# A change to a kernel

A Trainium2 kernel in raw Bass. Each change is traced through the code before it is run; then its result is given, and at the end why.

## The inputs

From the reference program:

~~~python
kernel_name = 'mk_gnn_resnorm_d1_gnn_r64_184bc8'
_drawn_inputs = setup_inputs
def setup_inputs(seed: int=0):
    np.random.seed(seed)
    _w = jnp.asarray
    def _rec_inputs():
        import jax
        import jax.numpy as jnp
        _gk = jax.random.key(seed)
        x = -0.0003713 + 1 * jax.random.normal(jax.random.fold_in(_gk, 1), (50000, 256), jnp.float32)
        src = jax.random.randint(jax.random.fold_in(_gk, 2), (25000,), 0, 50000, jnp.int32)
        dst = jnp.minimum((50000 * jax.random.uniform(jax.random.fold_in(_gk, 3), (25000,)) ** 2.0).astype(jnp.int32), 49999)
        _o = jnp.argsort(dst, stable=True)
        src = src[_o]
        dst = dst[_o]
        return (x, src, dst)
    x, src, dst = _rec_inputs()
    def _L0_gnn_setup():
        import jax, jax.numpy as jnp
        import numpy as np
        N = 50000
        E = 500000
        D = 256
        key = jax.random.key(seed)
        ks = jax.random.split(key, 12)
        s = 0.02
        x = jax.random.normal(ks[0], (N, D), dtype=jnp.float32)
        edge_index = jax.random.randint(ks[1], (2, E), 0, N, dtype=jnp.int64)
        W1 = jax.random.normal(ks[2], (D, 2 * D), dtype=jnp.float32) * s
        b1 = jax.random.normal(ks[3], (D,), dtype=jnp.float32) * s
        W2 = jax.random.normal(ks[4], (D, D), dtype=jnp.float32) * s
        b2 = jax.random.normal(ks[5], (D,), dtype=jnp.float32) * s
        w_ih = jax.random.normal(ks[6], (3 * D, D), dtype=jnp.float32) * s
        w_hh = jax.random.normal(ks[7], (3 * D, D), dtype=jnp.float32) * s
        b_ih = jax.random.normal(ks[8], (3 * D,), dtype=jnp.float32) * s
        b_hh = jax.random.normal(ks[9], (3 * D,), dtype=jnp.float32) * s
        gamma = jnp.ones((D,), dtype=jnp.float32)
        beta = jnp.zeros((D,), dtype=jnp.float32)
        return {'x': x, 'edge_index': edge_index, 'W1': W1, 'b1': b1, 'W2': W2, 'b2': b2, 'w_ih': w_ih, 'w_hh': w_hh, 'b_ih': b_ih, 'b_hh': b_hh, 'gamma': gamma, 'beta': beta}
    _L0_gnn_all = _L0_gnn_setup()
    _L0_gnn_in = {k: v for k, v in _L0_gnn_all.items() if k in ('W1', 'b1', 'W2', 'b2', 'w_ih', 'w_hh', 'b_ih', 'b_hh', 'gamma', 'beta')}
    del _L0_gnn_all
    return {'x': x, 'src': src, 'dst': dst, 'L0_gnn_W1': _L0_gnn_in['W1'], 'L0_gnn_b1': _L0_gnn_in['b1'], 'L0_gnn_W2': _L0_gnn_in['W2'], 'L0_gnn_b2': _L0_gnn_in['b2'], 'L0_gnn_w_ih': _L0_gnn_in['w_ih'], 'L0_gnn_w_hh': _L0_gnn_in['w_hh'], 'L0_gnn_b_ih': _L0_gnn_in['b_ih'], 'L0_gnn_b_hh': _L0_gnn_in['b_hh'], 'L0_gnn_gamma': _L0_gnn_in['gamma'], 'L0_gnn_beta': _L0_gnn_in['beta']}
def setup_inputs(seed=0):
    import zlib
    import numpy as np
    out = dict(_drawn_inputs(seed))
    spreads = {'L0_gnn_gamma': (1.0, 0.2), 'L0_gnn_beta': (0.0, 0.1)}
    factors = {'L0_gnn_W1': 7.12,
     'L0_gnn_b1': 8.0,
     'L0_gnn_W2': 6.92,
     'L0_gnn_b2': 8.0,
     'L0_gnn_w_ih': 6.696,
     'L0_gnn_b_ih': 5.35,
     'L0_gnn_b_hh': 8.0}
    for name, (base, spread) in spreads.items():
        noise = np.random.default_rng([zlib.crc32(name.encode()), seed]).standard_normal(out[name].shape)
        drawn = base * np.exp(spread * noise) if base else spread * noise
        out[name] = jnp.asarray(drawn.astype(out[name].dtype))
    for name, factor in factors.items():
        out[name] = (out[name] * factor).astype(out[name].dtype)
    return out
~~~

## The kernel

This version passes the check below. Parts that the changes do not touch are left out, as marked.

~~~python
from contextlib import ExitStack
import numpy as np
import concourse.bass as bass
from concourse import mybir
P = 128
D = 256
KC = D // P
G3 = 3 * D
NODES = 50000
EDGES = 25000
BLOCKS = 392
PAIRS = BLOCKS // 2
NODES_PAD = BLOCKS * P
TILES = 196
EDGES_PAD = TILES * P
QUAD = 4
SPAN = QUAD * P
LAG = 2 * QUAD
QU = 4
# ... lines 20 to 28 stand in the diff
EMPTY = float(1 << 20)
T_LOW = 8
CODE_EXP = 127 + 10 - 24
EPS_LN = 1e-5
EPS_CNT = 1e-8
C_IDENT, C_FROM, C_IOTA = 0, P, 2 * P
C_BLOCK = 3 * P
C_CODE = C_BLOCK + BLOCKS
C_PART = C_CODE + TILES
C_SLOT = C_PART + 1
C_ALL = C_SLOT + P
def constants():
    c = np.zeros((P, C_ALL), np.float32)
# ... lines 42 to 51 left out
def gnn_layer(nc, x, xt, src, dst, w1t, b1, w2, b2, wiht, whht, bih, bhh, gamma, beta, consts, out):
    f32, f32r, i32 = mybir.dt.float32, mybir.dt.float32r, mybir.dt.int32
    fp16 = mybir.dt.float16
    ACT, ALU = mybir.ActivationFunctionType, mybir.AluOpType
    ctx = ExitStack()
    with ctx:
        def sb(name, shape, dt=f32, until=ctx):
            return until.enter_context(nc.sbuf_tensor(name, shape, dt))
        def sem(name):
            return ctx.enter_context(nc.semaphore(name))
        def sems(name, n):
            return [sem(f"{name}{i}") for i in range(n)]
        messages = nc.dram_tensor("messages", [EDGES_PAD, ROW], f32, kind="Internal").ap()
        sums = [nc.dram_tensor(f"sums{h}", [PAIRS * P, ROW], f32, kind="Internal").ap() for h in range(2)]
        tile_blocks = nc.dram_tensor("tile_blocks", [TILES, P], fp16, kind="Internal").ap()
        counts = nc.dram_tensor("counts", [2, BLOCKS * P], f32, kind="Internal").ap()
        cst = sb("cst", [P, C_ALL])
        ident = cst[:, C_IDENT:C_IDENT + P]
        from_here, every, iota = (sb(n, [P, P], fp16) for n in ("from_here", "every", "iota"))
        slots = sb("slots", [P, P], fp16)
        blocks = sb("blocks", [P, BLOCKS], fp16)
        iota1 = sb("iota1", [P, P])
        srci, dsti = sb("srci", [P, TILES], i32), sb("dsti", [P, TILES], i32)
        blkf, locf, ranks = (sb(n, [P, TILES]) for n in ("blkf", "locf", "ranks"))
        slot_row = sb("slot_row", [P, BLOCKS], i32)
        slot_used = sb("slot_used", [P, BLOCKS])
        rcount = sb("rcount", [P, BLOCKS])
        whh = sb("whh", [P, KC, G3])
        wxh, wxl = sb("wxh", [P, KC, G3], f32r), sb("wxl", [P, KC, G3], f32r)
        bias_hn = sb("bias_hn", [P, D], f32r)
        bias_rows = sb("bias_rows", [P, ROW], f32r)
        ones = sb("ones", [P, P], f32r)
        gammab, betab = sb("gammab", [P, D]), sb("betab", [P, 2 * D])
# ... lines 85 to 90 stand in the diff
        before, put = sb("before", [P, ROW], f32r, until=early), sb("put", [P, ROW], f32r, until=early)
        total = sb("total", [P, 2, G3], until=early)
        bias_c, bias_gate = sb("bias_c", [P, G3], until=early), sb("bias_gate", [P, G3], until=early)
        edges_of, at_least_1 = sb("edges_of", [P, BLOCKS], until=early), sb("at_least_1", [P, BLOCKS], until=early)
        count_rows = sb("count_rows", [P, 4, 2, P], until=early)
        slot_bits, slot_parts = sb("slot_bits", [P, 3, BLOCKS], i32, until=early), sb("slot_parts", [P, 4, BLOCKS], until=early)
        eh, el = (sb(n, [P, 2, 2 * KC, SPAN], f32r, until=early) for n in ("eh", "el"))
        sil = sb("sil", [P, KC, SPAN], until=early)
        w1h, w1l = (sb(n, [P, 2 * KC, D], f32r, until=early) for n in ("w1h", "w1l"))
        xsrc, xdst = (sb(n, [P, XE, D], until=early) for n in ("xsrc", "xdst"))
        silh, sill = (sb(n, [P, 2, KC, SPAN], f32r, until=early) for n in ("silh", "sill"))
        wsh, wsl = sb("wsh", [P, KC, G3], f32r, until=early), sb("wsl", [P, KC, G3], f32r, until=early)
        b1s = sb("b1s", [P, KC], until=early)
        src_now, dst_now = sb("src_now", [P, 2, XE], i32, until=early), sb("dst_now", [P, 2, XE], i32, until=early)
        ohb, oha = sb("ohb", [P, 2, BLOCKS], fp16, until=early), sb("oha", [P, 2, P], fp16, until=early)
        ohl = sb("ohl", [P, 2, P], fp16, until=early)
# ... lines 107 to 112 stand in the diff
        w2s, b2s = sb("w2s", [P, KC, D], until=setup), sb("b2s", [P, KC], until=setup)
        b2b = sb("b2b", [P, KC, P], until=setup)
        wih = sb("wih", [P, KC, G3], until=setup)
        parity, place, pairi, loci = (sb(n, [P, TILES], i32, until=setup) for n in ("parity", "place", "pairi", "loci"))
        blkt = sb("blkt", [P, 2, P], fp16, until=setup)
        pairf, parityf = sb("pairf", [P, TILES], until=setup), sb("parityf", [P, TILES], until=setup)
        setup.close()
        msg = sb("msg", [P, EU, ROW], f32r, until=early)
        early.close()
        xs, xts = sb("xs", [P, QU, 2 * D]), sb("xts", [P, QU, 2 * D])
# ... lines 123 to 129 stand in the diff
        xh, xl = sb("xh", [P, QU, D], f32r), sb("xl", [P, QU, D], f32r)
        st1, ag1 = sb("st1", [P, QU, 2, 6]), sb("ag1", [P, QU, 2, 2])
        usum, nm2, sq2 = (sb(n, [P, QU, 2]) for n in ("usum", "nm2", "sq2"))
        ve1, ve2, rs1, rs2, nmr = (sb(n, [P, QU, 2]) for n in ("ve1", "ve2", "rs1", "rs2", "nmr"))
        uu, yy = sb("uu", [P, QU, 2 * D]), sb("yy", [P, QU, 2 * D])
        pn = [ctx.enter_context(nc.psum_tensor(f"banks{i}", [P, 2, 2, 512], f32)) for i in range(2)]
        pe_t, p_cum = pn[0][:, 0, 0, :], pn[0][:, 0, 1, :]
        p_tab, p_cnt = pn[0][:, 1, 0, :], pn[0][:, 1, 1, :]
        p_hid, p_g = pn[1][:, 0, :, :], pn[1][:, 1, :, :]
        ld_e, ld_c, ld_w1, ld_w = sem("ld_e"), sem("ld_c"), sem("ld_w1"), sem("ld_w")
        idx_ready, w1_hi, w1_ready = sem("idx_ready"), sem("w1_hi"), sem("w1_ready")
        wx_hi, wx_lo = sem("wx_hi"), sem("wx_lo")
        b2_ready, wc_mm, wc_hi, wc_lo = sem("b2_ready"), sem("wc_mm"), sem("wc_hi"), sem("wc_lo")
        rb_mm, rb_cp, rb_step, rb_ready = sem("rb_mm"), sem("rb_cp"), sem("rb_step"), sem("rb_ready")
        cn_ready, cn_mm, cn_cp, cn_put = sem("cn_ready"), sem("cn_mm"), sem("cn_cp"), sem("cn_put")
        idx_now = sem("idx_now")
        got_src, got_dst, e_stored = sems("got_src", XE), sems("got_dst", XE), sems("e_stored", EU)
        e_xt, e_hi, e_lo = sem("e_xt"), sem("e_hi"), sem("e_lo")
        e_hid, e_sil, e_sh, e_sl = sems("e_hid", KC), sems("e_sil", KC), sems("e_sh", KC), sems("e_sl", KC)
        e_g, e_gh, e_gl, e_loc = sems("e_g", 2), sems("e_gh", 2), sems("e_gl", 2), sem("e_loc")
        e_oh, e_cum, e_rank, e_one, e_tab = (sem(n) for n in ("e_oh", "e_cum", "e_rank", "e_one", "e_tab"))
        bt_mm, bt_cp, bt_put, e_later, e_slot = sem("bt_mm"), sem("bt_cp"), sem("bt_put"), sem("e_later"), sem("e_slot")
# ... lines 152 to 158 stand in the diff
        v_idx, v_got, v_one, v_sum, v_prev = (sem(n) for n in ("v_idx", "v_got", "v_one", "v_sum", "v_prev"))
# ... lines 160 to 166 stand in the diff
            if not isinstance(value, int) or value > 0:
                eng.wait_ge(s, value)
        def need_apart(eng, passed, s, value):
            need(eng, s, value)
            eng.sem_inc(passed)
        def slot(g, u):
            return g * 8 + u
# ... lines 174 to 177 left out
        def has_tile(g, u):
            return not isinstance(g, int) or 0 <= slot(g, u) < TILES
        def has_quad(g, u):
            return not isinstance(g, int) or 0 <= quad(g, u) < TILES // QUAD
        EDGE_SLOTS = TILES + LAG
        EDGE_HEAD = 12
        def edge_slots(eng, part, first=0, also=None):
            for n in range(first, EDGE_HEAD):
# ... lines 186 to 195 left out
        def nth(q, u):
            return (q if isinstance(q, int) else q - u) // QU + (0 if isinstance(q, int) else u // QU)
        def duo(q, u):
            return q // 2 + 1 if isinstance(q, int) else (q - u) // 2 + u // 2 + 1
        def node_turns(eng, parts, first, last):
            def step(q, u):
                for part, lag in parts:
                    if not isinstance(q, int) or 0 <= q + lag < PAIRS:
                        part(q + lag, (u + lag) % QU)
            head = QU * (-(min(lag for _, lag in parts) // QU) + 1)
            tail = PAIRS - QU * -(-max(lag for _, lag in parts) // QU)
            for q in range(first, head):
                step(q, q % QU)
            with eng.Fori(head // QU, tail // QU) as g:
                for u in range(QU):
                    step(g * QU + u, u)
            for q in range(tail, PAIRS + last):
                step(q, q % QU)
# ... lines 214 to 223 left out
        def _(sp):
            sp.dma_start(srci[:, :], src.rearrange("(p t) -> p t", p=P)).then_inc(ld_e, 16)
            sp.dma_start(dsti[:, :], dst.rearrange("(p t) -> p t", p=P)).then_inc(ld_e, 16)
            sp.dma_start(cst[:, :], consts).then_inc(ld_c, 16)
# ... lines 228 to 247 left out
            def load_near(g, u):
                if u % QUAD == 0 and has_quad(*ago(g, u, -QUAD)):
# ... lines 250 to 252 left out
                    sp.dma_start(near[:, side, :], rows.to_broadcast([P, SPAN])).then_inc(got_near[side], 16)
            def store_messages(g, u):
                g, u = ago(g, u, LAG)
                if has_tile(g, u):
# ... lines 257 to 259 left out
                    sp.wait_ge(e_loc, t + 1)
                    sp.dma_start(messages[bass.ds(t * P, P), :], msg[:, u % EU, :].bitcast(f32))\
                        .then_inc(e_stored[u % EU], 16)
# ... lines 263 to 270 left out
            with sp.If(n_levels > 1):
                sp.wait_ge(cn_put, 16 * len(CHUNKS))
                sp.sem_inc(v_cn)
                sp.wait_ge(v_zero, 4)
                for c in range(len(CHUNKS)):
                    store_counts(sp, c)
                with sp.Fori(0, PAIRS) as q:
                    for h in range(2):
                        sp.wait_ge(v_init, q * 2 + (h + 1))
                        sp.dma_start(sums[h][bass.ds(q * P, P), :], put[:, :].bitcast(f32)).then_inc(v_put, 16)
                        need_apart(sp, sp_passed, v_put, q * 32 + (16 * h + 16))
                sp.wait_ge(cn_put, 32 * len(CHUNKS))
                with sp.Fori(0, n_levels) as lv:
                    with sp.Fori(0, PAIRS) as q:
                        for h in range(2):
                            n = lv * BLOCKS + q * 2 + h
                            sp.dma_start(before[:, :].bitcast(f32), sums[h][bass.ds(q * P, P), :]).then_inc(v_prev, 16)
                            need_apart(sp, sp_passed, v_add, n + 1)
                            sp.dma_start(sums[h][bass.ds(q * P, P), :], put[:, :].bitcast(f32)).then_inc(v_put, 16)
                            need_apart(sp, sp_passed, v_put, n * 16 + 16 * (BLOCKS + 1))
# ... lines 291 to 299 stand in the diff
                need(sp, S["n_mm"], q - QU + 1)
                sp.dma_start(xts[:, u, :], xt[bass.ds(q * P, P), :]).then_inc(got_xt[u], 16)
            def load_rows(q, u):
                need(sp, S["n_diff"], q - QU + 1)
                need(sp, S["n_xb"], q - QU + 1)
                sp.dma_start(xs[:, u, :], x_pairs[bass.ds(q * P, P), :]).then_inc(got_x[u], 16)
            def store_y(q, u):
# ... lines 307 to 314 stand in the diff
            nc.gpsimd.indirect_dma_start(
                out=dst_tile, out_offset=None, in_=rows,
                in_offset=bass.IndirectOffsetOnAxis(ap=table, axis=0),
                bounds_check=bound, oob_is_err=False).then_inc(done, 16)
        @block.gpsimd
        def _(pool):
            last_row = pool.to_reg(EDGES_PAD - 1)
            pool.wait_ge(ld_e, 32)
            def gather_edges(t0, turn_no, side):
                if not isinstance(turn_no, int) or turn_no >= 2:
                    for u in range(XE):
                        pool.wait_ge(got_dst[u], 16 * (turn_no - 1))
                nc.gpsimd.tensor_copy(src_now[:, side, :], srci[:, bass.ds(t0, XE)]).then_inc(idx_now, 1)
                nc.gpsimd.tensor_copy(dst_now[:, side, :], dsti[:, bass.ds(t0, XE)]).then_inc(idx_now, 1)
                pool.wait_ge(idx_now, 2 * turn_no + 2)
                for u in range(XE):
                    need_apart(pool, pool_passed, e_xt, t0 + (u - XE + 1))
                    gather(xsrc[:, u, :], src_now[:, side, u:u + 1], x, got_src[u])
                    gather(xdst[:, u, :], dst_now[:, side, u:u + 1], x, got_dst[u])
# ... lines 334 to 339 stand in the diff
            pool.wait_ge(rb_ready, 2)
            for m in range(KC):
                pool.wait_ge(e_hid[m], TILES // QUAD)
                pool.wait_ge(e_sl[m], TILES // QUAD)
            for u in range(QU // 2, QU):
                for h in range(2):
                    nc.gpsimd.tensor_copy(mg[:, u, h, :], bias_rows[:, :].bitcast(f32)).then_inc(mg_zero, 1)
            pool.wait_ge(tab_ready, 1)
            pool.wait_ge(mg_zero, 2 * QU)
            for u in range(EU):
                pool.wait_ge(e_stored[u], 16 * (TILES // EU))
# ... lines 351 to 362 stand in the diff
                        if summed:
                            nc.gpsimd.dma_start(to, sums[h][bass.ds(q * P, P), :])\
                                .then_inc(got_m[2 * u + h], 16)
                        else:
                            gather(to, rows_now[:, 2 * u + h:2 * u + h + 1], messages, got_m[2 * u + h], last_row)
                def x_lo(q, u):
                    if not isinstance(q, int) or q >= 5:
                        pool.wait_ge(S["n_tg"], q - 3)
                    pool.wait_ge(S["n_xh"], q + 1)
                    need(pool, S["n_mm"], q - QU + 1)
                    nc.gpsimd.tensor_tensor(out=xl[:, u, :], in0=xts[:, u, D:2 * D], in1=xh[:, u, :].bitcast(f32),
                                            op=ALU.subtract).then_inc(S["n_xl"], 1)
                def add_beta(q, u):
                    need(pool, S["n_u"], q - QU + 1)
                    pool.wait_ge(got_x[u], 16 * (nth(q, u) + 1))
                    nc.gpsimd.tensor_tensor(out=xb[:, u, :], in0=xs[:, u, :], in1=betab[:, :], op=ALU.add)\
                        .then_inc(S["n_xb"], 1)
# ... lines 380 to 387 left out
                def inv_std2(q, u):
                    if u % 2 == 1:
                        pool.wait_ge(S["n_v2"], q + 1)
                        need(pool, S["n_y"], q - QU + 1)
# ... lines 392 to 395 left out
                node_turns(pool, ((inv_std1, -2), (inv_std2, -5), (x_lo, 1), (add_beta, -2), (gather_rows, 4), (copy_rows, 5)), first=-5, last=5)
# ... lines 397 to 399 left out
            with pool.If(n_levels > 1):
                with pool.Fori(0, n_levels) as lv:
                    with pool.Fori(0, BLOCKS) as b:
                        n = lv * BLOCKS + b
                        pool.wait_ge(v_rows, lv + 1)
                        pool.wait_ge(v_sum, n + 1)
                        nc.gpsimd.tensor_copy(rows_now[:, 0:1], slot_row[:, bass.ds(b, 1)]).then_inc(v_idx, 1)
# ... lines 407 to 413 stand in the diff
        @block.scalar
        def _(act):
            act.wait_ge(ld_w1, 16)
# ... lines 417 to 420 left out
            def edge_hi(g, u):
                t, k = slot(g, u), quad(g, u)
                act.wait_ge(e_xt, t + 1)
                need(act, e_hid[1], k - 1)
                nc.scalar.activation(eh[:, u // QUAD, :, (u % QUAD) * P:(u % QUAD + 1) * P],
                                     pe_t.rearrange("p (c e) -> p c e", c=2 * KC), ACT.Copy).then_inc(e_hi, 1)
            def edge_silu(g, u):
# ... lines 428 to 431 left out
                need(act, e_sl[m], k)
# ... lines 433 to 436 left out
            def edge_message_hi(g, u, part):
# ... lines 438 to 441 left out
                nc.scalar.activation(msg[:, u % EU, n0:n1], p_g[:, part, 0:n1 - n0], ACT.Copy).then_inc(e_gh[part], 1)
# ... lines 443 to 462 left out
            nc.scalar.activation(bias_c[:, 2 * D:G3], p_hid[:, 1, 0:D], ACT.Copy).then_inc(rb_cp, 1)
            def tail(n):
# ... lines 465 to 469 left out
                if n >= TILES + 4:
                    k = n - TILES - 4
                    nc.scalar.activation(mg[:, k // 2, k % 2, :], bias_rows[:, :].bitcast(f32), ACT.Copy).then_inc(mg_zero, 1)
# ... lines 473 to 486 left out
            def x_hi(q, u):
                act.wait_ge(got_xt[u], 16 * (nth(q, u) + 1))
                need(act, S["n_mm"], q - QU + 1)
                nc.scalar.activation(xh[:, u, :], xts[:, u, D:2 * D], ACT.Copy).then_inc(S["n_xh"], 1)
            def gates(q, u, h):
                act.wait_ge(S[f"n_g{h}"], q + 1)
                need(act, S["n_zd"], q - 1)
                nc.scalar.activation(rz[:, u % 2, h, :], pn[u % 2][:, h, 0, :], ACT.Sigmoid).then_inc(S[f"n_rz{h}"], 1)
# ... lines 495 to 498 left out
            def mean_scale(q, u):
                for h in range(2):
                    act.wait_ge(S[f"n_sg{h}"], q + 1)
# ... lines 502 to 504 left out
            def tanh(q, u):
                act.wait_ge(S["n_npre"], q + 1)
                need(act, S["n_xn"], q - 1)
                nc.scalar.activation(nt[:, u % 2, :], npre[:, u % 2, :], ACT.Tanh).then_inc(S["n_tanh"], 1)
            def last_norm(q, u):
                act.wait_ge(S["n_nmr"], q + 1)
                need(act, n_stored[u], 16 * nth(q, u))
                for h in range(2):
                    last = nc.scalar.activation(yy[:, u, h * D:(h + 1) * D], uu[:, u, h * D:(h + 1) * D],
                                                ACT.Identity, bias=nmr[:, u, h:h + 1], scale=rs2[:, u, h:h + 1])
                last.then_inc(S["n_y"], 1)
            def squares(q, u):
                act.wait_ge(S["n_nm2"], q + 1)
                need(act, S["n_v2"], q - QU + 1)
                for h in range(2):
                    last = nc.scalar.activation(xn[:, u, h * D:(h + 1) * D], uu[:, u, h * D:(h + 1) * D], ACT.Square,
                                                bias=nm2[:, u, h:h + 1], accum_out=sq2[:, u, h:h + 1])
                last.then_inc(S["n_sq2"], 1)
# ... lines 523 to 525 left out
        def _(dve):
            dve.wait_ge(ld_e, 32)
            dve.wait_ge(ld_c, 16)
            nc.vector.tensor_copy(from_here[:, :], cst[:, C_FROM:C_FROM + P]).then_inc(idx_ready, 1)
            nc.vector.memset(every[:, :], 1.0).then_inc(idx_ready, 1)
            nc.vector.tensor_copy(iota[:, :], cst[:, C_IOTA:C_IOTA + P]).then_inc(idx_ready, 1)
            nc.vector.tensor_copy(slots[:, :], cst[:, C_SLOT:C_SLOT + P]).then_inc(idx_ready, 1)
            nc.vector.tensor_copy(blocks[:, :], cst[:, C_BLOCK:C_BLOCK + BLOCKS]).then_inc(idx_ready, 1)
            nc.vector.tensor_scalar(iota1[:, :], cst[:, C_IOTA:C_IOTA + P], 1.0, None, ALU.add).then_inc(idx_ready, 1)
# ... lines 535 to 544 left out
            nc.vector.scalar_tensor_tensor(out=blkf[:, :], in0=pairf[:, :], scalar=2.0, in1=parityf[:, :],
                                           op0=ALU.mult, op1=ALU.add).then_inc(idx_ready, 1)
            nc.vector.tensor_scalar(locf[:, :], loci[:, :], 1.0, None, ALU.add).then_inc(idx_ready, 1)
# ... lines 548 to 569 left out
            def edge_later(g, u):
                t, side = slot(g, u), u // QUAD
                dve.wait_ge(got_near[side], 16 * (quad(g, u) // 2 + 1) if isinstance(g, int) else 16 * (g + 1))
# ... lines 573 to 576 left out
            def edge_one_hots(g, u):
# ... lines 578 to 583 left out
                nc.vector.tensor_scalar(ohl[:, u % 2, :], iota[:, :], 1.0, locf[:, bass.ds(t, 1)],
                                        ALU.add, ALU.is_equal).then_inc(e_one, 1)
                dve.wait_ge(e_slot, t + 1)
                nc.vector.tensor_scalar(oha[:, u % 2, :], slots[:, :], ranks[:, bass.ds(t, 1)],
                                        cst[:, bass.ds(C_CODE + t, 1)], ALU.is_equal, ALU.mult).then_inc(e_one, 1)
            def edge_silu_lo(g, u):
# ... lines 590 to 594 left out
                need(dve, e_g[1], k * QUAD - QUAD)
                nc.vector.tensor_tensor(sill[:, side, m, :], sil[:, m, :], silh[:, side, m, :].bitcast(f32),
                                        ALU.subtract).then_inc(e_sl[m], 1)
            def edge_message_lo(g, u, part):
                t = slot(g, u)
                n0, n1 = ((0, 2 * D), (2 * D, G3))[part]
                dve.wait_ge(e_gh[part], t + 1)
                nc.vector.tensor_tensor(msg[:, u % EU, HALF + n0:HALF + n1], p_g[:, part, 0:n1 - n0],
# ... lines 603 to 609 stand in the diff
                    edge_rank(g, u)
                    edge_one_hots(g, u)
                    edge_lo(g, u)
                    if has_tile(*ago(g, u, -1)):
# ... lines 614 to 640 left out
            def table_fields(step):
                nc.vector.tensor_scalar(slot_used[:, :], p_tab[:, 0:BLOCKS], 0.0, None, ALU.is_gt).then_inc(step, 1)
                nc.vector.tensor_scalar(empty, p_tab[:, 0:BLOCKS], 0.0, EMPTY, ALU.is_equal, ALU.mult).then_inc(step, 1)
# ... lines 644 to 648 left out
            def table_rows(step, n, done):
                dve.wait_ge(step, n + 5)
                nc.vector.tensor_scalar(first_row, high, float(-CODE_EXP), float(T_LOW * P), ALU.add, ALU.mult)\
                    .then_inc(step, 1)
                nc.vector.scalar_tensor_tensor(out=row, in0=low, scalar=float(P), in1=place_,
                                               op0=ALU.mult, op1=ALU.add).then_inc(step, 1)
# ... lines 655 to 659 left out
            hn_all, c_lo, c_hi = total[:, 0, 2 * D:G3], total[:, 1, :], put[:, 0:G3]
            b_hi, b_lo = before[:, 0:D], before[:, D:2 * D].bitcast(f32)
            def bias_step(n):
                if n == QUAD:
                    nc.vector.memset(bias_rows[:, :].bitcast(f32), 0.0).then_inc(rb_step, 1)
# ... lines 665 to 672 stand in the diff
                    nc.vector.tensor_tensor(b_lo, hn_all, b_hi.bitcast(f32), ALU.subtract).then_inc(rb_step, 1)
                if n == QUAD + 2:
                    dve.wait_ge(rb_cp, 2)
                    nc.vector.tensor_scalar(c_lo, bias_c[:, :], ident[:, SLOTS:SLOTS + 1], None, ALU.mult).then_inc(rb_step, 1)
# ... lines 677 to 683 stand in the diff
                    nc.vector.scalar_tensor_tensor(out=bias_hn[:, :], in0=b_hi.bitcast(f32), scalar=ident[:, 0:1],
                                                   in1=b_lo, op0=ALU.mult, op1=ALU.add).then_inc(rb_ready, 1)
                if n == QUAD + 4:
                    dve.wait_ge(rb_step, 7)
                    nc.vector.tensor_copy(c_hi, c_lo).then_inc(rb_step, 1)
                if n == QUAD + 5:
                    dve.wait_ge(rb_step, 8)
                    nc.vector.tensor_copy(bias_rows[:, 0:G3], c_hi.bitcast(f32)).then_inc(rb_step, 1)
                if n == QUAD + 6:
                    dve.wait_ge(rb_step, 9)
                    nc.vector.tensor_tensor(bias_rows[:, HALF:HALF + G3], c_lo, c_hi.bitcast(f32), ALU.subtract)\
                        .then_inc(rb_ready, 1)
            def tail(n):
# ... lines 697 to 705 left out
                if n == TILES + 3:
                    table_rows(t_step, 0, tab_ready)
                if n == TILES + 4:
# ... lines 709 to 713 left out
                    nc.vector.tensor_scalar(levi[:, :], levf[:, :], 521.0, 65536.0, ALU.mult, ALU.add).then_inc(lv_top, 1)
# ... lines 715 to 719 left out
            edge_slots(dve, edge_slot, first=QUAD, also=tail)
            dve.wait_ge(lv_ready, 1)
            n_levels = dve.value_load(levels[0:1, 0:1], min_val=1, max_val=MAX_LEVELS)
# ... lines 723 to 729 stand in the diff
                        last = nc.vector.tensor_scalar(count_rows[:, c, r, :], cst[:, C_IOTA:C_IOTA + P], float(SLOTS + r),
                                                       None, ALU.is_equal)
                    last.then_inc(v_zero, 1)
                def first_sums(b, stored):
                    need(dve, v_put, stored)
                    nc.vector.tensor_scalar(total[:, 0, :], bias_c[:, :], edges_of[:, bass.ds(b, 1)], None, ALU.mult)\
                        .then_inc(v_acc, 1)
                    dve.wait_ge(v_acc, b * 3 + 1)
                    nc.vector.scalar_tensor_tensor(out=total[:, 1, :], in0=bias_gate[:, :],
                                                   scalar=at_least_1[:, bass.ds(b, 1)], in1=total[:, 0, :],
                                                   op0=ALU.mult, op1=ALU.add).then_inc(v_acc, 1)
                    dve.wait_ge(v_acc, b * 3 + 2)
                    nc.vector.tensor_copy(put[:, 0:G3], total[:, 1, :]).then_inc(v_acc, 1)
                    dve.wait_ge(v_acc, b * 3 + 3)
                    nc.vector.tensor_tensor(put[:, HALF:HALF + G3], total[:, 1, :], put[:, 0:G3].bitcast(f32),
# ... lines 745 to 748 left out
                with dve.Fori(0, n_levels) as lv:
                    with dve.Fori(0, TILES) as t:
                        dve.wait_ge(v_tab, lv * TILES + t + 1)
                        nc.vector.tensor_scalar(ohb[:, 0, :], blocks[:, :], blkf[:, bass.ds(t, 1)], None,
                                                ALU.is_equal).then_inc(v_oh, 1)
                        nc.vector.tensor_scalar(oha[:, 0, :], slots[:, :], ranks[:, bass.ds(t, 1)],
                                                cst[:, bass.ds(C_CODE + t, 1)], ALU.is_equal, ALU.mult)\
# ... lines 756 to 758 left out
                    table_rows(v_step, lv * (TABLE_STEPS + 1), v_rows)
                    nc.vector.tensor_scalar(ranks[:, :], ranks[:, :], float(-SLOTS), None, ALU.add).then_inc(v_step, 1)
                    need_apart(dve, dve_passed, v_step, (lv + 1) * (TABLE_STEPS + 1))
# ... lines 762 to 770 stand in the diff
                        nc.vector.tensor_tensor(total[:, 0, :], sums_now, before[:, 0:G3].bitcast(f32), ALU.add)\
                            .then_inc(v_acc, 1)
                        dve.wait_ge(v_acc, n * 3 + (3 * BLOCKS + 1))
                        nc.vector.tensor_tensor(total[:, 1, :], total[:, 0, :], before[:, HALF:HALF + G3].bitcast(f32),
                                                ALU.add).then_inc(v_acc, 1)
                        dve.wait_ge(v_acc, n * 3 + (3 * BLOCKS + 2))
                        nc.vector.tensor_copy(put[:, 0:G3], total[:, 1, :]).then_inc(v_acc, 1)
# ... lines 778 to 793 stand in the diff
                dve.wait_ge(S["n_mm"], q + 1)
                nc.vector.tensor_tensor(rhn[:, u % 2, :, :], rz[:, u % 2, :, 0:D], pn[u % 2][:, :, 1, D:2 * D], ALU.mult)\
                    .then_inc(S["n_rhn"], 1)
            def n_input(q, u):
                dve.wait_ge(S["n_rhn"], q + 1)
                need(dve, S["n_tanh"], q - 1)
                nc.vector.tensor_tensor(npre[:, u % 2, :].rearrange("p (h d) -> p h d", h=2), rhn[:, u % 2, :, :],
                                        pn[u % 2][:, :, 1, 0:D], ALU.add).then_inc(S["n_npre"], 1)
            def subtract_n(q, u):
                dve.wait_ge(S["n_tanh"], q + 1)
                dve.wait_ge(got_x[u], 16 * (nth(q, u) + 1))
                nc.vector.tensor_tensor(diff[:, u % 2, :], xs[:, u, :], nt[:, u % 2, :], ALU.subtract)\
                    .then_inc(S["n_diff"], 1)
            def z_diff(q, u):
                dve.wait_ge(S["n_diff"], q + 1)
                nc.vector.tensor_tensor(zd[:, u % 2, :].rearrange("p (h d) -> p h d", h=2), rz[:, u % 2, :, D:2 * D],
                                        diff[:, u % 2, :].rearrange("p (h d) -> p h d", h=2), ALU.mult)\
                    .then_inc(S["n_zd"], 1)
            def x_new(q, u):
                dve.wait_ge(S["n_zd"], q + 1)
                need(dve, S["n_sq2"], q - QU + 1)
                nc.vector.tensor_tensor(xn[:, u, :], zd[:, u % 2, :], nt[:, u % 2, :], ALU.add).then_inc(S["n_xn"], 1)
            def scale_gamma(q, u):
                dve.wait_ge(S["n_a1"], q + 1)
                for h in range(2):
                    last = nc.vector.scalar_tensor_tensor(
                        out=tg[:, u % 2, h * D:(h + 1) * D], in0=xn[:, u, h * D:(h + 1) * D],
                        scalar=ag1[:, u, h, 0:1], in1=gammab[:, :], op0=ALU.subtract, op1=ALU.mult)
                last.then_inc(S["n_tg"], 1)
            def residual(q, u):
                dve.wait_ge(S["n_tg"], q + 1)
                dve.wait_ge(S["n_r1"], duo(q, u))
                dve.wait_ge(S["n_xb"], q + 1)
                need(dve, S["n_y"], q - QU + 1)
                for h in range(2):
                    last = nc.vector.scalar_tensor_tensor(
# ... lines 830 to 832 left out
                last.then_inc(S["n_u"], 1)
            def minus_mean(q, u):
                dve.wait_ge(S["n_u"], q + 1)
                need(dve, S["n_nmr"], q - QU + 1)
                nc.vector.tensor_scalar(nm2[:, u, :], usum[:, u, :], -1.0 / D, None, ALU.mult).then_inc(S["n_nm2"], 1)
# ... lines 838 to 841 left out
            def shift(q, u):
                dve.wait_ge(S["n_r2"], duo(q, u))
                need(dve, S["n_y"], q - QU + 1)
                nc.vector.tensor_tensor(nmr[:, u, :], nm2[:, u, :], rs2[:, u, :], ALU.mult).then_inc(S["n_nmr"], 1)
            def stats1(q, u):
                dve.wait_ge(S["n_xn"], q + 1)
                for h in range(2):
                    last = nc.vector.bn_stats(st1[:, u, h, :], xn[:, u, h * D:(h + 1) * D])
                last.then_inc(S["n_s1"], 1)
            def aggregate1(q, u):
                need_apart(dve, dve_passed, S["n_s1"], q + 1)
                for h in range(2):
                    last = nc.vector.bn_aggr(ag1[:, u, h, :], st1[:, u, h, :])
                last.then_inc(S["n_a1"], 1)
            def var_eps1(q, u):
                if u % 2 == 1:
                    dve.wait_ge(S["n_a1"], q + 1)
# ... lines 859 to 865 stand in the diff
            def mm(out_, lhsT, rhs, start, stop, skip=False):
                return nc.tensor.matmul(out_, lhsT, rhs, start=start, stop=stop, skip_group_check=skip)
            pe.wait_ge(ld_c, 16)
            pe.wait_ge(idx_ready, N_IDX)
            nc.tensor.transpose(p_g[:, 0, 0:P], blkf[:, 0:P], ident)
            nc.tensor.transpose(p_g[0:TILES - P, 0, P:2 * P], blkf[:, P:TILES], ident).then_inc(bt_mm, 1)
            def edge_transpose(g, u):
                t, nth_ = slot(g, u), quad(g, u) + 1
                pe.wait_ge(got_src[u % XE], 16 * nth_)
                pe.wait_ge(got_dst[u % XE], 16 * nth_)
                need(pe, e_lo, t)
                for c in range(2 * KC):
                    tile = (xsrc if c < KC else xdst)[:, u % XE, (c % KC) * P:(c % KC + 1) * P]
                    last = nc.tensor.transpose(pe_t[:, c * P:(c + 1) * P], tile, ident)
                last.then_inc(e_xt, 1)
            def edge_counted(g, u, first=False):
                pe.wait_ge(e_oh, slot(g, u) + 1)
                need(pe, e_rank, slot(g, u))
                mm(p_cum[:, 0:BLOCKS], every[:, :], ohb[:, u % 2, :], first, True, True).then_inc(e_cum, 1)
            def edge_table(g, u, first=False):
# ... lines 886 to 888 left out
                mm(p_tab[:, 0:BLOCKS], oha[:, u % 2, :], ohb[:, u % 2, :], first, True, True).then_inc(e_tab, 1)
            def edge_hidden(g, u):
# ... lines 891 to 897 left out
                for c in range(c0, c0 + KC):
# ... lines 899 to 901 left out
                    last = mm(o, wl, eh[:, side, c, :], False, c == 2 * KC - 1, True)
                if c0 == KC:
                    last.then_inc(e_hid[m], 1)
            def edge_project(g, u):
# ... lines 906 to 909 left out
                for part, (n0, n1) in enumerate(((0, 2 * D), (2 * D, G3))):
                    need(pe, e_gl[part], t)
                    o = p_g[:, part, 0:n1 - n0]
                    for m in range(KC):
# ... lines 914 to 916 left out
                        last = mm(o, l, wsh[:, m, n0:n1], False, m == KC - 1, True)
                    last.then_inc(e_g[part], 1)
# ... lines 919 to 933 left out
            for i in range(KC):
                for c, (n0, n1) in enumerate(((0, 2 * D), (2 * D, G3))):
                    for o in range(KC):
                        last = mm((p_hid, p_g)[i][:, c, 0:n1 - n0], w2s[:, o, i * P:(i + 1) * P], wih[:, o, n0:n1],
                                  o == 0, o == KC - 1)
                last.then_inc(wc_mm, 1)
            pe.wait_ge(b2_ready, KC)
            pe.wait_ge(wc_lo, 2)
            for c, (n0, n1) in enumerate(((0, 2 * D), (2 * D, G3))):
                for o in range(KC):
                    last = mm(p_hid[:, c, 0:n1 - n0], b2b[:, o, :], wih[:, o, n0:n1], o == 0, o == KC - 1)
            last.then_inc(rb_mm, 1)
# ... lines 946 to 948 left out
            def tail(n):
                if n == TILES + 3:
                    pe.wait_ge(lv_top, 1)
                    mm(p_cum[0:1, 0:P], top[:, :], ident, True, True).then_inc(lv_row, 1)
                if n == TILES + 4:
                    pe.wait_ge(cn_ready, 2)
                    pe.wait_ge(tab_ready, 1)
                    for of, bank in ((edges_of, p_cnt), (at_least_1, p_tab)):
                        for c, (b0, b1) in enumerate(CHUNKS):
                            last = nc.tensor.transpose(bank[0:b1 - b0, c * P:(c + 1) * P], of[:, b0:b1], ident)
                        last.then_inc(cn_mm, 1)
            edge_slots(pe, edge_slot, first=QUAD, also=tail)
            pe.wait_ge(rb_ready, 2)
            def segment_products(h, set_, one_hots, rows):
                for part, (n0, n1) in enumerate(((0, 2 * D), (2 * D, G3))):
                    o = set_[:, h, part, 0:n1 - n0]
                    mm(o, one_hots, rows[:, n0:n1], True, False, True)
                    last = mm(o, one_hots, rows[:, HALF + n0:HALF + n1], False, True, True)
                return last
# ... lines 968 to 973 left out
            with pe.If(n_levels > 1):
                pe.sem_inc(v_tab)
                pe.sem_inc(v_sum)
                with pe.Fori(0, n_levels) as lv:
                    def level_tile(t, first):
                        pe.wait_ge(v_oh, (lv * TILES + t) * 2 + 2)
                        mm(p_tab[:, 0:BLOCKS], oha[:, 0, :], ohb[:, 0, :], first, True, True).then_inc(v_tab, 1)
                    level_tile(0, True)
                    with pe.Fori(1, TILES) as t:
# ... lines 983 to 995 stand in the diff
                else:
                    pe.wait_ge(S["n_xl"], q + 1)
                pe.wait_ge(S[f"n_sc{h}"], q + 1)
                o = pn[u % 2]
                def with_x(to, n0, n1):
                    for c in range(KC):
                        if h == 0:
                            last = mm(to, xts[:, u, c * P:(c + 1) * P], whh[:, c, n0:n1], False, c == KC - 1, True)
                        else:
# ... lines 1005 to 1007 left out
                            last = mm(to, lo, wxh[:, c, n0:n1], False, c == KC - 1, True)
                    return last
                with_x(o[:, h, 0, :], 0, 2 * D).then_inc(S[f"n_g{h}"], 1)
                mm(o[:, h, 1, D:2 * D], ones[:, :], bias_hn[:, :], False, False, True)
                return with_x(o[:, h, 1, D:2 * D], 2 * D, G3)
            def products0(q, u):
                node_products(q, u, 0)
            def products1(q, u):
                node_products(q, u, 1).then_inc(S["n_mm"], 1)
# ... lines 1017 to 1045 left out
~~~

## The check

Each version is built for the chip and then run in the instruction-level simulator with its race detector on. The run must end, and the outputs must be finite and agree with the reference within bounds. A version can fail by a data race, a semaphore race, a deadlock, NaN or inf, wrong values, a read of memory that it has not written, or a refusal by the build. The simulator fills memory that was never written with NaN and refuses most reads of bytes that still belong to an earlier tile.

## Change 1, to the kernel above

~~~diff
--- before.py
+++ after.py
@@ -20,9 +20,9 @@
 TURNS = PAIRS // QU
 XE = 4
 EU = 4
-LOC = G3
-HALF = G3 + 4
-ROW = 2 * HALF
+HALF = G3
+HOT = 2 * G3
+ROW = HOT + P
 SLOTS = P - 2
 NEVER = -32000.0
 MAX_LEVELS = 200
@@ -85,6 +85,7 @@
         warm = sb("warm", [P, 1])
         rows_now = sb("rows_now", [P, 2 * QU], i32)
         halves = sb("halves", [P, 4])
+        zeros = sb("zeros", [P, 2, P])
         top, levf, levi = sb("top", [P, 1]), sb("levf", [1, 1]), sb("levi", [1, 1], i32)
         levels = sb("levels", [1, 1], i32)
         early = ExitStack()
@@ -107,6 +108,7 @@
         up_to_tile, later = sb("up_to_tile", [P, 2], until=early), sb("later", [P, 2], until=early)
         near = sb("near", [P, 2, SPAN], fp16, until=early)
         same = sb("same", [P, P], fp16, until=early)
+        oh_level = sb("oh_level", [P, P], f32r, until=early)
         picked = sb("picked", [P, BLOCKS], fp16, until=early)
         setup = ExitStack()
         stage = sb("stage", [P, 2 * KC, D], until=setup)
@@ -123,7 +125,6 @@
         xb, xn = sb("xb", [P, QU, 2 * D]), sb("xn", [P, QU, 2 * D])
         nt, diff, zd = (sb(n, [P, 2, 2 * D]) for n in ("nt", "diff", "zd"))
         mg = sb("mg", [P, QU, 2, ROW], f32r)
-        oh = sb("oh", [P, QU, 2, P], f32r)
         rz = sb("rz", [P, 2, 2, 2 * D])
         rhn, npre = sb("rhn", [P, 2, 2, D]), sb("npre", [P, 2, 2 * D])
         tg = sb("tg", [P, 2, 2 * D])
@@ -152,7 +153,7 @@
         got_near = sems("got_near", 2)
         pool_passed, dve_passed, sp_passed = sem("pool_passed"), sem("dve_passed"), sem("sp_passed")
         t_step, tab_ready, rc_step, rc_ready = sem("t_step"), sem("tab_ready"), sem("rc_step"), sem("rc_ready")
-        node_const, mg_zero = sem("node_const"), sem("mg_zero")
+        node_const, mg_zero, zeros_ready = sem("node_const"), sem("mg_zero"), sem("zeros_ready")
         lv_top, lv_row, lv_ready = sem("lv_top"), sem("lv_row"), sem("lv_ready")
         v_init, v_cn = sem("v_init"), sem("v_cn")
         v_zero, v_oh, v_tab, v_step, v_rows = (sem(n) for n in ("v_zero", "v_oh", "v_tab", "v_step", "v_rows"))
@@ -160,7 +161,7 @@
         v_acc, v_add, v_put, v_done = (sem(n) for n in ("v_acc", "v_add", "v_put", "v_done"))
         got_c = sems("got_c", QU)
         got_x, got_xt, got_m, n_stored = sems("got_x", QU), sems("got_xt", QU), sems("got_m", 2 * QU), sems("n_stored", QU)
-        names = ("n_oh n_sg0 n_sg1 n_sc0 n_sc1 n_g0 n_g1 n_mm n_rz0 n_rz1 n_rhn n_npre n_tanh n_diff n_xb n_zd n_xn"
+        names = ("n_sg0 n_sg1 n_sc0 n_sc1 n_g0 n_g1 n_mm n_rz0 n_rz1 n_rhn n_npre n_tanh n_diff n_xb n_zd n_xn"
                  " n_xh n_xl n_s1 n_a1 n_v1 n_r1 n_tg n_u n_nm2 n_sq2 n_v2 n_r2 n_nmr n_y").split()
         S = {n: sem(n) for n in names}
         def need(eng, s, value):
@@ -291,9 +292,12 @@
                 sp.sem_inc(v_done)
             x_pairs = x.rearrange("(r h) d -> r (h d)", h=2)
             out_pairs = out.rearrange("(r h) d -> r (h d)", h=2)
-            def load_counts(q, u):
-                need(sp, S["n_sg1"], q - QU + 1)
-                sp.dma_start(oh[SLOTS:P, u, :, :].bitcast(f32),
+            def load_one_hots(q, u):
+                if not isinstance(q, int) or q >= QU:
+                    for h in range(2):
+                        sp.wait_ge(S[f"n_sg{h}"], q - QU + 1)
+                    sp.dma_start(mg[0:SLOTS, u, :, HOT:ROW].bitcast(f32), zeros[0:SLOTS, :, :]).then_inc(got_c[u], 16)
+                sp.dma_start(mg[SLOTS:P, u, :, HOT:ROW].bitcast(f32),
                              counts[:, bass.ds(q * (2 * P), 2 * P)].rearrange("r (h l) -> r h l", h=2)).then_inc(got_c[u], 16)
             def load_x(q, u):
                 need(sp, S["n_xl"], q - QU + 1)
@@ -307,8 +311,9 @@
                 sp.wait_ge(S["n_y"], q + 1)
                 sp.dma_start(out_pairs[bass.ds(q * P, P), :], yy[:, u, :]).then_inc(n_stored[u], 16)
             sp.wait_ge(cn_put, 16 * len(CHUNKS))
-            sp.wait_ge(tab_ready, 1)
-            node_turns(sp, ((store_y, -8), (load_counts, 3), (load_x, 3), (load_rows, 2)), first=-4, last=8)
+            sp.wait_ge(mg_zero, 2 * QU)
+            sp.wait_ge(zeros_ready, 1)
+            node_turns(sp, ((load_one_hots, 4), (store_y, -8), (load_x, 3), (load_rows, 2)), first=-4, last=8)
             for s in range(QU):
                 sp.wait_ge(n_stored[s], 16 * TURNS)
         def gather(dst_tile, table, rows, done, bound=None):
@@ -334,6 +339,7 @@
             E_TURNS = TILES // XE
             gather_edges(0, 0, 0)
             nc.gpsimd.memset(halves[:, :], -0.5).then_inc(node_const, 1)
+            nc.gpsimd.memset(zeros[:, :, :], 0.0).then_inc(zeros_ready, 1)
             with pool.Fori(0, E_TURNS // 2) as g:
                 for side in range(2):
                     gather_edges((g * 2 + (side + 1)) * XE, g * 2 + (side + 1), (side + 1) % 2)
@@ -351,12 +357,15 @@
             def node_stage(summed):
                 def copy_rows(q, u):
                     if u % 2 == 0 and not summed:
-                        need(pool, S["n_oh"], q - QU + 2)
+                        if not isinstance(q, int) or q >= QU:
+                            for v in range(4):
+                                pool.wait_ge(got_m[2 * u + v], 16 * nth(q, u))
                         nc.gpsimd.tensor_copy(rows_now[:, 2 * u:2 * u + 4], slot_row[:, bass.ds(2 * q, 4)])\
                             .then_inc(idx_now, 1)
                 def gather_rows(q, u):
                     if u % 2 == 0 and not summed:
                         pool.wait_ge(idx_now, 2 * E_TURNS + duo(q, u))
+                    pool.wait_ge(got_c[u], 32 * nth(q, u) + 16)
                     for h in range(2):
                         to = mg[:, u, h, :].bitcast(f32)
                         need_apart(pool, pool_passed, S[f"n_sg{h}"], q - QU + 1)
@@ -407,7 +416,6 @@
                         need_apart(pool, pool_passed, v_idx, n + 1)
                         gather(mg[:, 0, 0, :].bitcast(f32), rows_now[:, 0:1], messages, v_got, last_row)
                 pool.wait_ge(v_done, 1)
-                pool.wait_ge(tab_ready, 2)
                 node_stage(True)
             with pool.Else():
                 node_stage(False)
@@ -603,7 +611,8 @@
                                         msg[:, u % EU, n0:n1].bitcast(f32), ALU.subtract).then_inc(e_gl[part], 1)
             def edge_local(g, u):
                 need(dve, e_stored[u % EU], 16 * quad(g, u))
-                nc.vector.tensor_copy(msg[:, u % EU, LOC:LOC + 1], locf[:, bass.ds(slot(g, u), 1)]).then_inc(e_loc, 1)
+                nc.vector.tensor_scalar(msg[:, u % EU, HOT:ROW], iota1[:, :], locf[:, bass.ds(slot(g, u), 1)], None,
+                                        ALU.is_equal).then_inc(e_loc, 1)
             def edge_slot(g, u):
                 here = has_tile(g, u)
                 if here:
@@ -665,8 +674,6 @@
                     nc.vector.tensor_copy(b_hi, hn_all).then_inc(rb_step, 1)
                 if n == QUAD + 1:
                     dve.wait_ge(rb_mm, 1)
-                    nc.vector.memset(msg[:, :, LOC:HALF].bitcast(f32), 0.0).then_inc(node_const, 1)
-                    nc.vector.memset(msg[:, :, HALF + G3:ROW].bitcast(f32), 0.0).then_inc(node_const, 1)
                     nc.vector.tensor_tensor(bias_gate[:, 0:2 * D], bias_gate[:, 0:2 * D], total[:, 0, 0:2 * D], ALU.add)\
                         .then_inc(rb_step, 1)
                     dve.wait_ge(rb_step, 2)
@@ -677,7 +684,7 @@
                     dve.wait_ge(rb_step, 4)
                     nc.vector.tensor_scalar(b_lo, b_lo, ident[:, 1:2], None, ALU.mult).then_inc(rb_step, 1)
                 if n == QUAD + 3:
-                    dve.wait_ge(node_const, 3)
+                    dve.wait_ge(node_const, 1)
                     dve.wait_ge(rb_step, 6)
                     nc.vector.scalar_tensor_tensor(out=c_lo, in0=bias_gate[:, :], scalar=ident[:, P - 1:P], in1=c_lo,
                                                    op0=ALU.mult, op1=ALU.add).then_inc(rb_step, 1)
@@ -723,7 +730,7 @@
             with dve.If(n_levels > 1):
                 nc.vector.memset(put[:, :].bitcast(f32), 0.0).then_inc(v_zero, 1)
                 dve.wait_ge(v_zero, 1)
-                nc.vector.tensor_copy(put[:, LOC:LOC + 1], cst[:, C_PART:C_PART + 1]).then_inc(v_zero, 1)
+                nc.vector.tensor_copy(put[:, HOT:ROW], ident).then_inc(v_zero, 1)
                 dve.wait_ge(v_cn, 1)
                 for r in range(2):
                     for c in range(len(CHUNKS)):
@@ -762,9 +769,8 @@
                     with dve.Fori(0, BLOCKS) as b:
                         n = lv * BLOCKS + b
                         dve.wait_ge(v_got, n * 16 + 16)
-                        nc.vector.tensor_scalar(oh[:, 0, 0, :], iota1[:, :], mg[:, 0, 0, LOC:LOC + 1].bitcast(f32),
-                                                slot_used[:, bass.ds(b, 1)], ALU.is_equal, ALU.mult)\
-                            .then_inc(v_one, 1)
+                        nc.vector.tensor_scalar(oh_level[:, :], mg[:, 0, 0, HOT:ROW].bitcast(f32),
+                                                slot_used[:, bass.ds(b, 1)], None, ALU.mult).then_inc(v_one, 1)
                         dve.wait_ge(v_sum, n + 2)
                         dve.wait_ge(v_prev, n * 16 + 16)
                         sums_now = pn[1][:, 0, :, :].rearrange("p k n -> p (k n)")[:, 0:G3]
@@ -778,16 +784,6 @@
                         dve.wait_ge(v_acc, n * 3 + (3 * BLOCKS + 3))
                         nc.vector.tensor_tensor(put[:, HALF:HALF + G3], total[:, 1, :], put[:, 0:G3].bitcast(f32),
                                                 ALU.subtract).then_inc(v_add, 1)
-                nc.vector.memset(slot_used[:, :], 1.0).then_inc(tab_ready, 1)
-                dve.wait_ge(tab_ready, 2)
-            def one_hot(q, u):
-                for h in range(2):
-                    need(dve, S[f"n_sg{h}"], q - QU + 1)
-                    dve.wait_ge(got_m[2 * u + h], 16 * (nth(q, u) + 1))
-                    last = nc.vector.tensor_scalar(oh[0:SLOTS, u, h, :], iota1[0:SLOTS, :],
-                                                   mg[0:SLOTS, u, h, LOC:LOC + 1].bitcast(f32),
-                                                   slot_used[0:SLOTS, bass.ds(q * 2 + h, 1)], ALU.is_equal, ALU.mult)
-                last.then_inc(S["n_oh"], 1)
             def gated_h(q, u):
                 dve.wait_ge(S["n_rz0"], q + 1)
                 dve.wait_ge(S["n_rz1"], q + 1)
@@ -859,7 +855,7 @@
                     nc.vector.tensor_scalar(ve1[:, u - 1:u + 1, :], ag1[:, u - 1:u + 1, :, 1], EPS_LN, None, ALU.add)\
                         .then_inc(S["n_v1"], 1)
             node_turns(dve, ((gated_h, -1), (aggregate1, -2), (n_input, -1), (shift, -7), (var_eps2, -5), (var_eps1, -2), (residual, -4), (minus_mean, -4),
-                             (subtract_n, -1), (z_diff, -1), (x_new, -1), (one_hot, 2), (scale_gamma, -3), (stats1, -1)),
+                             (subtract_n, -1), (z_diff, -1), (x_new, -1), (scale_gamma, -3), (stats1, -1)),
                        first=-2, last=7)
         @block.tensor
         def _(pe):
@@ -983,13 +979,12 @@
                         level_tile(t, False)
                     with pe.Fori(0, BLOCKS) as b:
                         pe.wait_ge(v_one, lv * BLOCKS + b + 1)
-                        segment_products(0, pn[1], oh[:, 0, 0, :], mg[:, 0, 0, :]).then_inc(v_sum, 1)
+                        segment_products(0, pn[1], oh_level[:, :], mg[:, 0, 0, :]).then_inc(v_sum, 1)
             def segment_sum(q, u):
-                pe.wait_ge(S["n_oh"], q + 1)
-                pe.wait_ge(got_c[u], 16 * (nth(q, u) + 1))
                 need(pe, S["n_npre"], q - 1)
                 for h in range(2):
-                    segment_products(h, pn[u % 2], oh[:, u, h, :], mg[:, u, h, :]).then_inc(S[f"n_sg{h}"], 1)
+                    pe.wait_ge(got_m[2 * u + h], 16 * (nth(q, u) + 1))
+                    segment_products(h, pn[u % 2], mg[:, u, h, HOT:ROW], mg[:, u, h, :]).then_inc(S[f"n_sg{h}"], 1)
             def node_products(q, u, h):
                 if h == 0:
                     pe.wait_ge(got_xt[u], 16 * (nth(q, u) + 1))
~~~

### Trace

1. Hunks in order.
- Constants: `HALF` 772 to 768, `ROW` 1544 to 1664, new `HOT = 1536`. This resizes `bias_rows`, `before`, `put`, `msg`, `mg` and the DRAM `messages` and `sums`.
- New `zeros` (1024 B, kept) and `oh_level` (512 B, early); `oh` (4096 B) goes.
- Semaphore `zeros_ready` is new, `n_oh` is gone.
- SP: `load_one_hots` writes `mg[..., HOT:ROW]` by DMA, incrementing `got_c`.
- Pool: memset of `zeros`; `copy_rows` waits on `got_m`; `gather_rows` waits on `got_c`; the `tab_ready` 2 wait goes.
- DVE: `edge_local` writes a one-hot; two memsets of `msg` go and `node_const` drops to 1; `put` takes `ident`; `oh_level` replaces the level one-hot; `one_hot` goes.
- PE: `segment_sum` waits on `got_m` and takes its stationary operand from `mg`.

2. `got_c` counts. For q = 0, `load_one_hots` issues one DMA, giving 16, and Pool waits 32*0+16. For q = 4 it issues two, for a total of 48, and Pool waits 32*1+16 = 48. For q = 192, nth is 48: 16 + 32*48 = 1552, the value awaited. Each wait is for everything issued so far, and the next pair needs `n_sg` of this turn, which needs `got_m`. The Trainium skill's DMA page says only the full count means landed; these are full counts.

3. Do stale one-hots survive an out-of-bounds gather? In the first turn `mg` is copied from `bias_rows`, memset to 0.0 over the full ROW with only columns 0:1536 written after. Later turns write `zeros` to rows 0:126 before the gather. Rows 126 and 127 get counts. Closed by `nc.vector.memset(bias_rows[:, :].bitcast(f32), 0.0)` and the zero DMA.

4. Summed path. `to` spans all 128 rows, so the `sums` DMA overwrites the counts rows too. It follows the `got_c` wait, so it is ordered. Its content is `ident`, and rows 126 and 127 of `ident` equal what `count_rows` produces from `is_equal` with `SLOTS + r`. The values agree.

5. `oh_level`: `mg` HOT times `slot_used`. An unfilled row holds finite stale bytes times 0. DVE waits `v_got` before reading; it rewrites `oh_level` for b+1 only after having waited `v_sum` n+2 for b (the initial increment supplies one). Ordered.

6. Removed waits. `node_const` was 3 with two memsets; only Pool's `halves` increment remains, so 1 matches. `tab_ready` 2 is removed on both sides. The removed memsets covered pad columns that no longer exist; 0:768, 768:1536 and 1536:1664 of `msg` are all written. PE's `got_m` waits cover both h. `zeros` is written by Pool and SP waits `zeros_ready`.

7. Space and placement. `early` is closed before `xs` is allocated, so the node buffers reuse the early bytes. Kept buffers come to about 46.4 KB and early through `msg` to about 158.7 KB: about 205.1 KB against about 212,800 B, so it fits with about 7.7 KB left. The reuse itself needs offsets from the base of `early`, all sizes being multiples of 32.
- `before` to 6656, `put` 13312, `total` 19456, `bias_c` 22528, `bias_gate` 25600, `edges_of` 27168, `at_least_1` 28736, `count_rows` 32832, `slot_bits` 37536, `slot_parts` 43808.
- `eh` to 60192, `el` 76576, `sil` 80672, `w1h` 84768, `w1l` 88864, `xsrc` 92960, `xdst` 97056, `silh` 97056 to 105248, `sill` to 113440.

8. Late buffers from the same base: `xs`, `xts`, `xb`, `xn` take 4 × 8192 = 32768; `nt`, `diff`, `zd` take 12288, so `mg` starts at 45056. Its new size is 4*2*1664*4 = 53248, ending at 98304. The old size was 49408, ending at 94464, while the old `silh` began at 97056 − 960 = 96096. So `mg` formerly stopped 1632 B before `silh`; now it runs 1248 B into it.

9. Which parts meet? `mg[:, 3, 1, :]` is 91648..98304. Its last 1248 B are columns 1352:1664, lying on `silh[:, 0, 0, 0:312]`. That is side 0, m = 0, the first 312 columns of SPAN, so the first three tiles of a quad.

10. Who writes `mg[:, 3, 1, :]` first? Pool does, in `for u in range(QU // 2, QU)` with `tensor_copy(mg[:, u, h, :], bias_rows...)`. Its waits are `rb_ready` 2, `e_hid[m]` 49 and `e_sl[m]` 49 for both m. `e_hid` covers PE's reads of `eh`, `el`, `w1h`, `w1l` and the transposes of `xsrc` and `xdst` ahead of them. `e_sl` covers DVE's reads of `sil` and `silh`.

11. Do those waits cover PE's reads of `silh`? There are 49 quads, 0..48; sides alternate, as `u // QUAD` with 8 slots per turn shows, so quad 48 (tiles 192..195) is on side 0. `edge_project` for those tiles multiplies `silh` and `sill` by `wsh` and `wsl`. It needs `sill`, so it comes after the very `e_sl` increments that release Pool. The operand lines 906-909 and 914-916 are left out, but `sill` has no other producer, and the completion signals of the projection are `e_g`. Pool waits on no `e_g`, and its `e_stored` waits stand after these copies.

12. Could another wait close it? `rb_ready` comes from slots about QUAD+6, long before. `need(dve, e_g[1], k * QUAD - QUAD)` before `sill` of quad 48 gives `e_g` 188 at most, which says nothing of tiles 192..194. Pool's fourth copy is therefore unordered with PE's reads of `silh` for tiles 192, 193 and 194. The Trainium skill's overview says engines run in parallel and order only through semaphores.

13. Effect: the race detector sees a Pool write and PE reads of the same SBUF bytes with no ordering. Values could be spoiled too, if Pool wins. ScalarE's tail copies go to u = 0 and 1, bytes below 71680, within `eh` and `el`, away from `silh`.

14. Remaining places. `oh_level` near 131 KB lies beyond `mg` and the other node buffers of that range in use during levels; `before`, `put` and `total` lie under `xs` and `xts`, whose loads follow SP's level work. `edge_local` on DVE uses `iota1` and `locf`, both in SBUF and legal. `mg` as stationary f32r holds 0, 1 or counts.

15. Weighing: the protocol changes hold. The grown `mg` reaches into `silh`, and Pool's early initialisation is guarded for `xdst` and `sil` but not for PE's last projections. This is met in the edge tail on every schedule, before any node result. The forecast is a data race; the remaining doubt is whether the allocator places buffers from the freed base in order.

Verdict before the run: it fails with a data race (chance of passing: 10 in 100).

### Result

The version failed with a data race.

~~~text
RaceCondition: Single-core race (core 0)
READ(silh) without proper synchronization with prior op WRITE(mg) which is Pool instruction #500, but this READ is only synchronized with Pool instructions through #488.
Prior Instruction I-904 :  PL TensorCopy out=[dt.float32r@mg_set+11648:[[13312, 128], [1, 1664]]] in=[dt.float32@bias_rows_set:[[1664, 128], [1, 1664]]]  update:S[mg_zero]++1
Current Instruction I-5804 :  PE Matmult wait:S[e_gl0]>=192 out=[dt.float32@banks1_set+1024:[[2048, 128], [1, 512]]] in=[dt.float32r@wsh_set:[[1536, 128], [1, 512]], dt.float32r@silh_set:[[2048, 128], [1, 128]]] start_tensor_calc=True stop_tensor_calc=False tile_size=(128, 128) tile_position=(0, 0) 
~~~

## Why change 1 failed

Another version passed the same check. Against the failing version:

~~~diff
--- before.py
+++ after.py
@@ -95,10 +95,13 @@
         edges_of, at_least_1 = sb("edges_of", [P, BLOCKS], until=early), sb("at_least_1", [P, BLOCKS], until=early)
         count_rows = sb("count_rows", [P, 4, 2, P], until=early)
         slot_bits, slot_parts = sb("slot_bits", [P, 3, BLOCKS], i32, until=early), sb("slot_parts", [P, 4, BLOCKS], until=early)
+        oh_level = sb("oh_level", [P, P], f32r, until=early)
         eh, el = (sb(n, [P, 2, 2 * KC, SPAN], f32r, until=early) for n in ("eh", "el"))
         sil = sb("sil", [P, KC, SPAN], until=early)
         w1h, w1l = (sb(n, [P, 2 * KC, D], f32r, until=early) for n in ("w1h", "w1l"))
         xsrc, xdst = (sb(n, [P, XE, D], until=early) for n in ("xsrc", "xdst"))
+        near = sb("near", [P, 2, SPAN], fp16, until=early)
+        same = sb("same", [P, P], fp16, until=early)
         silh, sill = (sb(n, [P, 2, KC, SPAN], f32r, until=early) for n in ("silh", "sill"))
         wsh, wsl = sb("wsh", [P, KC, G3], f32r, until=early), sb("wsl", [P, KC, G3], f32r, until=early)
         b1s = sb("b1s", [P, KC], until=early)
@@ -106,9 +109,6 @@
         ohb, oha = sb("ohb", [P, 2, BLOCKS], fp16, until=early), sb("oha", [P, 2, P], fp16, until=early)
         ohl = sb("ohl", [P, 2, P], fp16, until=early)
         up_to_tile, later = sb("up_to_tile", [P, 2], until=early), sb("later", [P, 2], until=early)
-        near = sb("near", [P, 2, SPAN], fp16, until=early)
-        same = sb("same", [P, P], fp16, until=early)
-        oh_level = sb("oh_level", [P, P], f32r, until=early)
         picked = sb("picked", [P, BLOCKS], fp16, until=early)
         setup = ExitStack()
         stage = sb("stage", [P, 2 * KC, D], until=setup)
~~~

The message names Pool's write at `mg_set+11648`. That offset is 7*1664, so the write is `mg[:, 3, 1, :]`. The read is PE's matmul on `silh[:, 0, 0, 0:128]`, with `e_gl0` at 192, which is tile 192.

The cause is placement, computed from the code. Both regions start where `early` starts. `mg` begins at byte 45056 and, at `ROW` 1664, ends at 98304. `silh` begins at 97056. They share 1248 B, columns 0:312 of side 0, m = 0. The kernel before the change left 1632 B between them (94464 against 96096).

Before copying, Pool waits for `e_hid[m]` and `e_sl[m]` at `TILES // QUAD`. Those order it after the hidden products and DVE's subtraction, but not after PE's projection, which reads `silh` afterwards. It waits on `e_stored` only after the copies.

Both hunks of the repair move `oh_level`, `near` and `same` (2816 B) ahead of `silh`, which then starts at 99872, 1568 B past `mg`. The overlap is really gone, though only by placement. `mg` now ends on `near`, which DVE likely finishes before the last `e_sl`; the body of `edge_later` is left out.

The deciding rule comes from the skill's overview: engines run in parallel and only semaphores order them. A chip could therefore multiply overwritten `silh` values (not run).

The trace in hindsight. The forecast was right. Steps 8 to 12 decided it: the byte sums, `mg[:, 3, 1, :]`, side 0 for quad 48 and the missing `e_g` wait all recount correctly, and the message confirms buffer, slice and tile. The result settles step 15's doubt whether the allocator places buffers "from the freed base in order".

Step 14 is false in "`before`, `put` and `total` lie under `xs` and `xts`": `total` ends at 19456 and `xts` at 16384, so `total` also lies under `xb`, which Pool writes after `v_done`.

Step 11 inferred the projection's operands from left-out lines; the message's Matmult on `wsh` and `silh` bears it out.

To carry over. When a change widens a buffer allocated over freed ones, recompute the byte ranges of both generations, and check that each early write into the new buffer waits for the last reader of every old buffer it now covers, not only for that buffer's producer.
